# A change to a kernel

A Trainium2 kernel in raw Bass. Each change is traced through the code before it is run; then its result is given, and at the end why.

## The inputs

From the reference program:

~~~python
kernel_name = 'mk_gps_d1_gnn_r16_95bb1b'
~~~

The reference program's inputs, by name, type and shape:

~~~text
x: float32 [3125, 256]
src: int32 [100000]
dst: int32 [100000]
edge_attr_16: float32 [100000, 16]
L0_gnn_W_l: float32 [256, 256]
L0_gnn_b_l: float32 [256]
L0_gnn_W_r: float32 [256, 256]
L0_gnn_b_r: float32 [256]
L0_gnn_W_e: float32 [256, 16]
L0_gnn_att: float32 [4, 64]
L0_gnn_bias: float32 [256]
L0_mix_Wq: float32 [4, 256, 256]
L0_mix_Wk: float32 [4, 256, 256]
L0_mix_Wv: float32 [4, 256, 256]
L0_mix_Wo: float32 [4, 256, 256]
L0_mix_bo: float32 [4, 256]
L0_mix_ln1_g: float32 [4, 256]
L0_mix_ln1_b: float32 [4, 256]
L0_mix_W1: float32 [4, 256, 1024]
L0_mix_b1: float32 [4, 1024]
L0_mix_W2: float32 [4, 1024, 256]
L0_mix_b2: float32 [4, 256]
L0_mix_ln2_g: float32 [4, 256]
L0_mix_ln2_b: float32 [4, 256]
L0_ffn_Wr: float32 [256, 8]
L0_ffn_W1s: float32 [256, 1024]
L0_ffn_b1s: float32 [1024]
L0_ffn_W2s: float32 [1024, 256]
L0_ffn_b2s: float32 [256]
L0_ffn_W1p: float32 [8, 256, 1024]
L0_ffn_b1p: float32 [8, 1024]
L0_ffn_W2p: float32 [8, 1024, 256]
L0_ffn_b2p: float32 [8, 256]
~~~

## The kernel

This version passes the check below. Parts that the changes do not touch are left out, as marked.

~~~python
from contextlib import ExitStack
import numpy as np
import concourse.bass as bass
from concourse import mybir
F32 = mybir.dt.float32
I32 = mybir.dt.int32
U32 = mybir.dt.uint32
ALU = mybir.AluOpType
ACT = mybir.ActivationFunctionType
AX = mybir.AxisListType
N, D = 3125, 256
P = 125
NT = N // P
GT = 5
NG = NT // GT
# ... lines 16 to 21 left out
TE = 128
NTE = -(-E // TE)
NOWHERE = 1 << 20
WN = 112
NW = -(-N // WN)
GH = 4
HD = D // GH
GW = HD + 2
# ... lines 30 to 41 left out
ITEMS = 128 * CH
# ... lines 43 to 49 left out
WEIGH, SUM, ADD = 10, 11, 12
# ... lines 51 to 57 left out
EPS = 1e-5
# ... lines 59 to 74 left out
def layer_norm(v, s, tag, n, src, dst, st, mv, ve, rstd):
    v.sem_inc(s[tag + "_seen"], 1)
    for j in range(GT):
        v.bn_stats(st[:, j, :], src(j)).then_inc(s[tag + "_stats"], 1)
    v.wait_ge(s[tag + "_stats"], GT * n + GT)
    v.sem_inc(s[tag + "_seen"], 1)
    for j in range(GT):
        v.bn_aggr(mv[:, j, :], st[:, j, :]).then_inc(s[tag + "_aggr"], 1)
    v.wait_ge(s[tag + "_aggr"], GT * n + GT)
    v.tensor_scalar(ve[:, :], mv[:, :, 1], EPS, None, ALU.add).then_inc(s[tag + "_vareps"], 1)
    v.wait_ge(s[tag + "_rstd"], n + 1)
    for j in range(GT):
        v.tensor_scalar(dst(j), src(j), mv[:, j, 0:1], rstd[:, j:j + 1],
                        ALU.subtract, ALU.mult).then_inc(s[tag + "_out"], 1)
def rstd_side(p, s, tag, n, ve, rstd, mhalf):
    p.wait_ge(s[tag + "_vareps"], n + 1)
    p.tensor_tensor(rstd[:, :], ve[:, :], mhalf[:, :], ALU.pow).then_inc(s[tag + "_rstd"], 1)
def all_stats(v, s, tag, src, st, mv, ve, ready=None):
    for t in range(NT):
        if ready and t % GT == 0:
            ready(t // GT)
        v.bn_stats(st[:, t, :], src(t)).then_inc(s[tag + "_stats"], 1)
    v.wait_ge(s[tag + "_stats"], NT)
    for t in range(NT):
        v.bn_aggr(mv[:, t, :], st[:, t, :]).then_inc(s[tag + "_aggr"], 1)
    v.wait_ge(s[tag + "_aggr"], NT)
    v.tensor_scalar(ve[:, :], mv[:, :, 1], EPS, None, ALU.add).then_inc(s[tag + "_vareps"], 1)
    v.wait_ge(s[tag + "_rstd"], 1)
def normalised(v, s, tag, g, src, dst, mv, rstd):
    for t in range(g * GT, (g + 1) * GT):
        v.tensor_scalar(dst(t), src(t), mv[:, t, 0:1], rstd[:, t:t + 1], ALU.subtract, ALU.mult).then_inc(s[tag + "_out"], 1)
def row(x, g, j):
    return x[:, g * GT + j, :] if isinstance(g, int) else x[:, bass.ds(g * GT + j, 1), :].rearrange("p a d -> p (a d)")
def picked(a, l):
# ... lines 109 to 115 stand in the diff
        def ps(name, shape):
            return c.enter_context(nc.psum_tensor(name, shape, F32))
        KE = sb("m_ke", [P, NT, D])
        HT = sb("m_ht", [128, KC, N])
        H2 = sb("m_h2", [128, KC, GN])
        N2 = sb("m_n2", [P, GT, D])
        HID = sb("m_hid", [128, FC, GN])
        QE = sb("m_qe", [P, 2, GT, D])
        QH = HID[0:P, :, :].rearrange("p f n -> p (f n)")[:, 0:3 * GT * D].rearrange("p (g j d) -> p g j d", g=3, d=D)
        wqkv = sb("m_wqkv", [128, KC, 3 * D])
        wo = sb("m_wo", [128, KC, D])
        w1 = sb("m_w1", [128, KC, FF])
        w2 = sb("m_w2", [128, FC, D])
        ln2 = sb("m_ln2", [128, 2, KC])
        b1 = sb("m_b1", [128, FC])
        bias = sb("m_bias", [P, 2, D])
        ones = sb("m_ones", [128, 128])
        st = sb("m_st", [P, GT, 6])
        mv = sb("m_mv", [P, GT, 2])
# ... lines 135 to 144 stand in the diff
        qsum = sb("m_qsum", [P, NG, GT * MH])
        qrec = sb("m_qrec", [P, NG, GT * MH])
        KM = sb("m_kmax", [P, D])
        KG = sb("m_kgroup", [P, 2, D])
        KS = sb("m_ksum", [P, GT, D])
        KX = KS
        kcol = sb("m_kcol", [128, KC])
        kdiag = sb("m_kdiag", [128, KC, 128])
        KH = sb("m_kh", [128, KC, D])
        KB = sb("m_kb", [128, KC, D])
        CT = sb("m_ct", [128, KC, 128])
        rk = sb("m_rk", [128, KC])
        MO = sb("m_mo", [128, KC, D])
        pH = ps("m_pH", [128, 4, 512])
# ... lines 159 to 161 left out
        block = c.enter_context(nc.Block())
# ... lines 163 to 179 left out
        def _(sp):
            def load_ln1(l):
                sp.dma_start(ln1[:, 0, :], picked(w["ln1_g"], l)).then_inc(s["m_ln1_w"], 16)
                sp.dma_start(ln1[:, 1, :], picked(w["ln1_b"], l)).then_inc(s["m_ln1_w"], 16)
# ... lines 184 to 195 left out
            sp.sem_inc(s["m_ln1_w"], 32)
# ... lines 197 to 201 left out
                load_attn(l + 1)
                sp.wait_ge(s["m_o_out"], PER_O * l + PER_O + 2)
                load_ff(l + 1)
            sp.wait_ge(s["m_ksums"], DEPTH)
            sp.wait_ge(s["m_xx"], 16 * NG)
            for g in range(NG):
                tiles = slice(g * GT, (g + 1) * GT)
                sp.dma_start(KE[:, tiles, :], xx_d[:, tiles, :]).then_inc(s[f"m_whole{g}"], 16)
            for g in range(NG):
                sp.wait_ge(s[f"m_whole{g}"], 16)
        @block.gpsimd
        def _(p):
            p.memset(mhalf[:, :], -0.5).then_inc(s["m_const"], 1)
            p.memset(ones[:, :], 1.0).then_inc(s["m_const"], 1)
# ... lines 216 to 223 stand in the diff
                rows = slice(g * GN, (g + 1) * GN) if isinstance(g, int) else bass.ds(g * GN, GN)
                p.dma_start(parts[:, 0, :, :], group(x, g)).then_inc(s["m_parts"], 16)
                p.dma_start(parts[:, 1, :, :], group(xn_d, g)).then_inc(s["m_parts"], 16)
                p.dma_start(parts[:, 2, :, :], sums_d[rows, :].rearrange("(t p) d -> p t d", p=P)).then_inc(s["m_parts"], 16)
            def summed(g, n):
                p.wait_ge(s["m_parts"], 48 * n + 48)
                p.sem_inc(s["m_seen"], 1)
                p.tensor_tensor(parts[:, 0, :, :], parts[:, 0, :, :], parts[:, 1, :, :], ALU.add).then_inc(s["m_sum"], 1)
                p.wait_ge(s["m_sum"], 2 * n + 1)
                p.tensor_tensor(parts[:, 0, :, :], parts[:, 0, :, :], parts[:, 2, :, :], ALU.add).then_inc(s["m_sum"], 1)
                p.wait_ge(s["m_sum"], 2 * n + 2)
                p.sem_inc(s["m_seen"], 1)
                p.dma_start(group(xx_d, g), parts[:, 0, :, :]).then_inc(s["m_xx"], 16)
            parts_of(0)
            p.wait_ge(s["m_zero"], 1)
            p.dma_start(xg_d.rearrange("(c p) d -> p c d", p=128),
                        zero[:, :].unsqueeze(1).broadcast_to([128, xg_d.shape[0] // 128, D])).then_inc(s["m_zeroed"], 16)
            def rstd_of(n):
                rstd_side(p, s, "m_ln", n, ve, rstd, mhalf[:, 0:GT])
            def next_parts(g):
                p.wait_ge(s["m_xx"], 16 * g)
                p.sem_inc(s["m_seen"], 1)
# ... lines 246 to 280 left out
        def _(pe):
            def cols(g, j):
                return slice((g * GT + j) * P, (g * GT + j + 1) * P) if isinstance(g, int) else bass.ds((g * GT + j) * P, P)
            def transposes(n, src, ready, count, outs):
# ... lines 285 to 287 left out
                for k in range(KC):
                    for j in range(GT):
                        ins = pe.transpose(pT[:, GT * k + j, 0:P], src(j)[:, k * 128:(k + 1) * 128], ident[0:P, 0:P])
# ... lines 291 to 302 left out
            def context(l, g, first, last, q_turned):
                pe.wait_ge(s["m_kexp"], NG * l + g + 1)
                for j in range(GT):
                    f, e = first and j == 0, last and j == GT - 1
                    n_, k_ = row(KK, g, j), row(KE, g, j)
# ... lines 308 to 354 left out
            with pe.Fori(0, DEPTH) as l:
                def ln1_turned(g):
                    transposes(PER_T * l + FILL_LN1[g], lambda j: row(KK, g, j), "m_ln_out", 50 * l + LN1_DONE[g], PER_O * l)
                def q_turned(g):
                    transposes(PER_T * l + FILL_Q[g], lambda j: queries(g)[:, j, :], "m_qn", NG * l + g + 1, PER_O * l)
                def k_max_turned():
                    pe.wait_ge(s["m_kmax"], l + 1)
                    for k in range(KC):
                        ins = pe.transpose(pO0[:, k * 128:k * 128 + P], KM[:, k * 128:(k + 1) * 128], ident[0:P, 0:P])
# ... lines 364 to 408 left out
                    pe.wait_ge(s["m_o_out"], PER_O * l + m + 1)
                    pe.matmul(pO[m], CT[:, m, :], wo[:, m, :], start=True, stop=True).then_inc(s["m_o_full"], 1)
                pe.wait_ge(s["m_o_out"], PER_O * l + 4)
                attn_out(l, 0, OUT_FIRST, 0)
                attn_out(l, 1, OUT_ATTN(0), 1)
                transposes(T2(l, 0), lambda j: N2[:, j, :], "m_ln_out", 50 * l + 45, PER_O * l + OUT_ATTN(0) + GT)
                pe.wait_ge(s["m_ff_w"], 16 * FF_DMAS * l + 16 * FF_DMAS)
                for g in range(NG - 1):
                    if g:
                        attn_out(l, g + 1, OUT_ATTN(g), 1)
                    hidden(l, g)
                    transposes(T2(l, g + 1), lambda j: N2[:, j, :], "m_ln_out", 50 * l + 10 * g + 50, PER_O * l + OUT_ATTN(g) + GT)
                    mlp_out(l, g, OUT_MLP(g), 0)
                hidden(l, NG - 1)
# ... lines 423 to 428 stand in the diff
                        u = NT * n + g * GT + j
                        a.wait_ge(s["m_kq_full"], TILES * l + u + 1)
                        a.activation(queries(g)[:, j, :] if n else row(KE, g, j), pH[0:P, ROWS_OF(u), 0:D], ACT.Copy).then_inc(s["m_kq_act"], 1)
                def q_exp(g):
                    a.wait_ge(s["m_qless"], NG * l + g + 1)
                    a.activation(queries(g), queries(g), ACT.Exp, scale=QK_SCALE).then_inc(s["m_qexp"], 1)
                def k_exp(g):
                    a.wait_ge(s["m_ksub"], NG * l + g + 1)
                    kg = KE[:, g * GT:(g + 1) * GT, :]
                    a.activation(kg, kg, ACT.Exp, scale=QK_SCALE).then_inc(s["m_kexp"], 1)
                for g in range(NG):
                    rows_out(0, g, range(GT))
                rows_out(1, 0, range(GT))
                rows_out(1, 1, (0, 1, 2, 3))
# ... lines 443 to 471 left out
        def _(v):
            def norm(n, src, dst):
                layer_norm(v, s, "m_ln", n, src, dst, st, mv, ve, rstd)
# ... lines 475 to 486 left out
            def q_less(l, g):
# ... lines 488 to 490 left out
                v.tensor_tensor(by_heads(queries(g)), by_heads(queries(g)), qmax[:, :].unsqueeze(2).broadcast_to([P, GT * MH, MD]),
                                ALU.subtract).then_inc(s["m_qless"], 1)
# ... lines 493 to 513 left out
                v.wait_ge(s["m_qexp"], NG * l + g + 1)
                v.tensor_reduce(qsum[:, g, :], by_heads(queries(g)), AX.X, ALU.add).then_inc(s["m_qsum"], 1)
                v.wait_ge(s["m_qsum"], NG * l + g + 1)
                v.reciprocal(qrec[:, g, :], qsum[:, g, :]).then_inc(s["m_qrec"], 1)
            def add_rows(l, g, base, parity, which, n):
                x = XS[:, g * GT:(g + 1) * GT, :] if isinstance(g, int) else XS[:, bass.ds(g * GT, GT), :]
                v.tensor_tensor(x, x, bias[:, which, :].unsqueeze(1).broadcast_to([P, GT, D]), ALU.add).then_inc(s["m_biased"], 1)
                v.wait_ge(s["m_biased"], 2 * NG * l + n + 1)
                v.sem_inc(s["m_bias_seen"], 1)
                for j in range(GT):
                    v.wait_ge(s["m_o_full"], PER_O * l + base + j + 1)
                    x = row(XS, g, j)
                    v.tensor_tensor(x, x, pO[(j + parity) % 2][0:P, :], ALU.add).then_inc(s["m_o_out"], 1)
            def norm_after(l, g, n, base, dst):
                v.wait_ge(s["m_o_out"], PER_O * l + base + GT + 2)
# ... lines 529 to 554 stand in the diff
                    out_transposed(PER_T * l + FILL_LN1[g], group_cols(g), ln1)
                def q_out(g):
                    out_transposed(PER_T * l + FILL_Q[g], group_cols(g))
                def k_less(g):
                    if g == 0:
                        v.wait_ge(s["m_kmax_rows"], l + 1)
                        v.sem_inc(s["m_k_seen"], 1)
                    kg = KE[:, g * GT:(g + 1) * GT, :]
                    v.tensor_tensor(kg, kg, pO0[0:P, 256:512].unsqueeze(1).broadcast_to([P, GT, D]), ALU.subtract).then_inc(s["m_ksub"], 1)
                ln1_out(0)
                ln1_out(1)
                v.wait_ge(s["m_o_out"], PER_O * l + 2)
                norm(2 * NG * l, lambda j: row(XS, NG - 1, j), lambda j: row(KK, NG - 1, j))
                ln1_out(2)
                ln1_out(3)
# ... lines 570 to 579 left out
                for k in range(KC):
                    v.tensor_scalar(kdiag[:, k, :], ident[:, :], kcol[:, k:k + 1], None, ALU.mult).then_inc(s["m_kdiag"], 1)
# ... lines 582 to 602 left out
                for k in range(KC):
                    v.tensor_scalar(KB[:, k, :], pH[:, 2, 0:D], ln1[:, 1, k:k + 1], None, ALU.mult).then_inc(s["m_kb"], 1)
                v.wait_ge(s["m_moment"], l + 1)
                v.wait_ge(s["m_kb"], KC * l + KC)
                v.sem_inc(s["m_k_seen"], 1)
                for k in range(KC):
                    v.scalar_tensor_tensor(out=KH[:, k, :], in0=pH[:, k, 0:D], scalar=ln1[:, 0, k:k + 1], in1=KB[:, k, :],
# ... lines 610 to 626 left out
                def whole(g, base):
                    v.wait_ge(s["m_o_out"], PER_O * l + base + GT + 2)
                    v.wait_ge(s[f"m_whole{g}"], 16)
                    x, rest = XS[:, g * GT:(g + 1) * GT, :], KE[:, g * GT:(g + 1) * GT, :]
                    v.tensor_tensor(x, x, rest, ALU.add).then_inc(s["m_added"], 1)
                    v.wait_ge(s["m_added"], g + 1)
                def ln1_after(g):
                    if last:
                        whole(g, OUT_MLP(g))
                    norm_after(l, g, 10 * l + 2 * g + 3, OUT_MLP(g), lambda j: row(KK, g, j))
# ... lines 637 to 641 left out
                    out_transposed(T2(l, g + 1), to_h2, ln2)
                    add_rows(l, g, OUT_MLP(g), 0, 1, 2 * g + 2)
                ff_group(0, True)
                if last:
                    for g in range(1, NG - 1):
                        ff_group(g, False)
                else:
                    with v.Fori(1, NG - 1) as g:
                        ff_group(g, False)
                ln1_after(NG - 2)
                add_rows(l, NG - 1, OUT_LAST, 1, 1, 2 * NG - 1)
                if last:
                    whole(NG - 1, OUT_LAST)
                    norm(2 * NG * DEPTH, lambda j: row(XS, NG - 1, j), lambda j: row(KK, NG - 1, j))
# ... lines 656 to 662 stand in the diff
        def kept(name, shape, dt=F32):
            return keep.enter_context(nc.sbuf_tensor(name, shape, dt))
        XRW = kept("g_xr", [128, NW, GD])
        SRCX = kept("g_srcx", [TE, ITEMS], I32)
        DLX = kept("g_dlx", [TE, ITEMS])
        WP = kept("g_wp", [1, ITEMS // IG], I32)
        attx = kept("g_attx", [128, GD])
        we = kept("g_we", [ED, GD])
        bias = kept("g_bias", [WN, D])
        with ExitStack() as c:
            XL = c.enter_context(nc.sbuf_tensor("p_xl", [WN, NW, GD], F32))
            XT = c.enter_context(nc.sbuf_tensor("p_xt", [128, KC, NW * WN], F32))
            wlr = c.enter_context(nc.sbuf_tensor("p_wlr", [128, KC, 2, GD], F32))
            blr = c.enter_context(nc.sbuf_tensor("p_blr", [WN, 2, GD], F32))
            attb = c.enter_context(nc.sbuf_tensor("p_attb", [128, D], F32))
            st = c.enter_context(nc.sbuf_tensor("p_st", [P, NT, 6], F32))
            mv = c.enter_context(nc.sbuf_tensor("p_mv", [P, NT, 2], F32))
# ... lines 680 to 685 stand in the diff
                return c.enter_context(nc.sbuf_tensor(name, shape, dt))
            ends_i = sb("i_ends_i", [NW, 2, NTE], I32)
            below = sb("i_below", [NW, 2, NTE])
            wbase = sb("i_wbase", [NW, 2])
            counts = sb("i_counts", [NW, 2])
            nitems = sb("i_nitems", [NW, 1])
            evens = sb("i_evens", [NW, NTE // 2 + 1])
            wide = sb("i_wide", [NW, 2, 128])
            one28 = sb("i_one28", [NW, 128])
            upto = sb("i_upto", [NW, NW])
            inum = sb("i_inum", [128, CH])
            lane = sb("i_lane", [128, NW])
            tab = sb("i_tab", [128, 3, NW])
            shift = sb("i_shift", [128, NW])
# ... lines 700 to 724 left out
            pN = c.enter_context(nc.psum_tensor("i_pN", [128, 512], F32))
            pX = [pT[0:TE, 4 * n, :] for n in range(2)]
            block = c.enter_context(nc.Block())
            @block.sync
            def _(sp):
                def x_group(q):
                    sp.dma_start(XS[:, q * GT:(q + 1) * GT, :], x[:, q * GT:(q + 1) * GT, :]).then_inc(s[f"p_x{q}"], 16)
# ... lines 732 to 776 left out
            def _(a):
                def x_group(q):
                    a.dma_start(XS[:, q * GT:(q + 1) * GT, :], x[:, q * GT:(q + 1) * GT, :]).then_inc(s[f"p_x{q}"], 16)
# ... lines 780 to 785 left out
                for q in range(NG):
                    a.wait_ge(s["p_t_full"], q + 1)
                    for k in range(KC):
                        ins = a.activation(XT[:, k, q * GN:(q + 1) * GN].rearrange("p (j n) -> p j n", j=GT), pT[:, GT * k:GT * k + GT, 0:P], ACT.Copy)
                    ins.then_inc(s["p_t_out"], 1)
                    a.wait_ge(s["p_ln_out"], GT * q + GT)
                    a.dma_start(xn_d[:, q * GT:(q + 1) * GT, :], XS[:, q * GT:(q + 1) * GT, :]).then_inc(s["p_xn_d"], 16)
                    for w in range(READY[q], READY[q + 1]):
                        a.wait_ge(s["p_lr"], w + 1)
                        a.activation(XL[:, w, :], pP[0:WN, w % 4, 0:GD], ACT.Copy).then_inc(s["p_xl"], 1)
                a.wait_ge(s["i_ea"], 32)
                a.dma_start(eat_d[0:128, :], eaT[:, :]).then_inc(s["i_ea_out"], 16)
                a.dma_start(ea_d[0:128, :], ea[:, :]).then_inc(s["i_ea_out"], 16)
                for n in range(CH):
                    a.wait_ge(s["i_x"], CH + n + 1)
                    a.activation(DLX[:, n * 128:(n + 1) * 128], pX[(CH + n) % 2], ACT.Copy).then_inc(s["i_dl_out"], 1)
                a.wait_ge(s["i_ea_out"], 32)
                a.wait_ge(s["p_xn_d"], 16 * NG)
            @block.gpsimd
# ... lines 805 to 811 stand in the diff
                p.iota(lane[:, :], pattern=[[1, NW]], base=0, channel_multiplier=0, allow_small_or_imprecise_dtypes=True).then_inc(s["i_const"], 1)
                p.memset(edge[:, :], -1.0).then_inc(s["i_const"], 1)
                p.memset(one28[:, :], 1.0).then_inc(s["i_const"], 1)
                p.memset(beyond[:, :], NTE).then_inc(s["i_const"], 1)
                p.wait_ge(s["i_const"], 7)
                p.affine_select(out=upto[:, :], in_=one28[:, 0:NW], compare_op=ALU.is_ge, fill=0.0, base=0,
                                pattern=[[1, NW]], channel_multiplier=-1).then_inc(s["i_upto"], 1)
                def rstd_of(q):
                    p.wait_ge(s["p_ln_vareps"], q + 1)
                    p.tensor_tensor(rstd[:, q * GT:(q + 1) * GT], ve[:, q * GT:(q + 1) * GT], mhalf[:, 0:GT], ALU.pow).then_inc(s["p_ln_rstd"], 1)
                for q in range(3):
                    rstd_of(q)
                p.wait_ge(s["i_tile"], 1)
                for k in range(CH):
                    at = bass.IndirectOffsetOnAxis(ap=tile_i[:, k:k + 1], axis=0)
                    p.indirect_dma_start(out=src_i[:, k, :], out_offset=None, in_=g["src"], in_offset=at).then_inc(s["i_src" if k else "i_src0"], 16)
                    p.indirect_dma_start(out=dst_i[:, k, :], out_offset=None, in_=g["dst"], in_offset=at).then_inc(s["i_dst"], 16)
                    if k == 0:
# ... lines 830 to 835 stand in the diff
                p.wait_ge(s["i_x_out"], 1)
                p.wait_ge(s["p_t_full"], NG)
                p.wait_ge(s["p_xn_d"], 16 * NG)
                p.wait_ge(s["p_xl_d"], 16 * (NW // XW))
                for n in range(IG * EARLY):
                    p.indirect_dma_start(out=zone[:, n * GD:(n + 1) * GD], out_offset=None, in_=xl_d,
                                         in_offset=bass.IndirectOffsetOnAxis(ap=SRCX[:, n:n + 1], axis=0)).then_inc(s["g_early"], 16)
                p.wait_ge(s["g_early"], 16 * IG * EARLY)
            @block.tensor
            def _(pe):
                def window(n, w):
                    for k in range(KC):
                        ins = pe.matmul(pP[0:WN, w % 4, 0:GD], XT[:, k, w * WN:(w + 1) * WN], wlr[:, k, n, :], start=(k == 0), stop=(k == KC - 1))
                    ins.then_inc(s["p_lr"], 1)
                def index_turned(n):
# ... lines 851 to 855 left out
                    elif n == CH:
                        pe.wait_ge(s["i_dl"], 1)
                    if 2 <= n < CH + 2:
                        pe.wait_ge(s["i_x_out"], n - 1)
                    elif n >= CH + 2:
                        pe.wait_ge(s["i_dl_out"], n - CH - 1)
                    pe.transpose(pX[n % 2], (src_f if n < CH else dl)[:, n % CH, :], ident[:, :]).then_inc(s["i_x"], 1)
                for q in range(NG):
                    pe.wait_ge(s["p_ln_out"], GT * (q + 1))
                    if q:
                        pe.wait_ge(s["p_t_out"], q)
                    for k in range(KC):
                        for j in range(GT):
                            ins = pe.transpose(pT[:, GT * k + j, 0:P], XS[:, GT * q + j, k * 128:(k + 1) * 128], ident[0:P, 0:P])
                    ins.then_inc(s["p_t_full"], 1)
# ... lines 871 to 877 stand in the diff
                            pe.wait_ge(s["p_xl"], w - 3)
                        window(0, w)
                    if q == 0:
                        pe.wait_ge(s["i_wide"], 2)
                        pe.wait_ge(s["i_upto"], 1)
                        pe.matmul(pN[:, 0:NW], wide[:, 0, :], upto[:, :], start=True, stop=True)
                        pe.matmul(pN[:, NW:2 * NW], wide[:, 0, :], ident[0:NW, 0:NW], start=True, stop=True)
                        pe.matmul(pN[:, 2 * NW:3 * NW], wide[:, 1, :], ident[0:NW, 0:NW], start=True, stop=True).then_inc(s["i_tab"], 1)
                    elif q == 1:
                        pe.wait_ge(s["i_pair"], 2)
                        pe.transpose(pN[0:2 * CH, 128:256], pair[:, :, :].rearrange("p n c -> p (n c)"), ident[:, :]).then_inc(s["i_pair_turned"], 1)
                index_turned(0)
                for w in range(NW):
                    if w < 4:
# ... lines 892 to 897 left out
                    if w == ANY_TURN:
                        pe.wait_ge(s["i_any"], 2)
                        pe.transpose(pN[0:2 * CH, 0:128], anyb[:, :, :].rearrange("p n c -> p (n c)"), ident[:, :]).then_inc(s["i_any_turned"], 1)
            @block.vector
            def _(v):
# ... lines 903 to 914 left out
                def x_stats(q):
                    v.wait_ge(s[f"p_x{q}"], 16)
                    for t in range(q * GT, (q + 1) * GT):
                        v.bn_stats(st[:, t, :], XS[:, t, :]).then_inc(s["p_ln_stats"], 1)
                    v.wait_ge(s["p_ln_stats"], GT * q + GT)
                    for t in range(q * GT, (q + 1) * GT):
                        v.bn_aggr(mv[:, t, :], st[:, t, :]).then_inc(s["p_ln_aggr"], 1)
                    v.wait_ge(s["p_ln_aggr"], GT * q + GT)
                    v.tensor_scalar(ve[:, q * GT:(q + 1) * GT], mv[:, q * GT:(q + 1) * GT, 1], EPS, None, ALU.add).then_inc(s["p_ln_vareps"], 1)
                def x_norm(q):
                    v.wait_ge(s["p_ln_rstd"], q + 1)
                    normalised(v, s, "p_ln", q, lambda t: XS[:, t, :], lambda t: XS[:, t, :], mv, rstd)
# ... lines 927 to 937 left out
                then(v.tensor_tensor(nitems[:, :], counts[:, 0:1], counts[:, 1:2], ALU.subtract))
# ... lines 939 to 946 left out
                then(v.tensor_tensor(shift[:, :], tab[:, 2, :], tab[:, 0, :], ALU.subtract))
# ... lines 948 to 992 left out
                def between(w):
# ... lines 994 to 999 left out
                    elif w == 3:
                        v.wait_ge(s["i_next"], 1)
                        v.wait_ge(s["i_base"], 1)
                        v.tensor_tensor(dl[:, :, :], dst_f[:, :, :], base[:, :].unsqueeze(2).broadcast_to([128, CH, TE]), ALU.subtract).then_inc(s["i_dl"], 1)
# ... lines 1004 to 1033 left out
        with ExitStack() as mid:
            ACC = mid.enter_context(nc.sbuf_tensor("g_acc", [WN, NW, MW], F32))
            with ExitStack() as c:
                def sb(name, shape, dt=F32):
                    return c.enter_context(nc.sbuf_tensor(name, shape, dt))
# ... lines 1039 to 1056 left out
                OH = sb("b_oh", [TE, 2, IG, WN])
# ... lines 1058 to 1061 left out
                pS = c.enter_context(nc.psum_tensor("a_pS", [128, IG, 512], F32))
                pM = c.enter_context(nc.psum_tensor("b_pM", [128, 2, 512], F32))
                pA = c.enter_context(nc.psum_tensor("c_pA", [128, 512], F32))
                pY = c.enter_context(nc.psum_tensor("c_pY", [128, 512], F32))
                block = c.enter_context(nc.Block())
                TILES_AT, GATHER_AT, STORE_AT = 0, 2, 5
                def by_item(row):
                    return row.rearrange("p (h i) -> p h i", h=GH)
                def gathered(k):
                    if k < ZSLOTS:
                        return zone[:, k * IG * GD:(k + 1) * IG * GD].rearrange("p (i d) -> p i d", i=IG)
# ... lines 1073 to 1163 left out
                def _(p):
                    p.iota(node[:, :], pattern=[[0, 1]], base=0, channel_multiplier=1, allow_small_or_imprecise_dtypes=True).then_inc(s["a_const"], 1)
                    p.iota(nodes[:, :], pattern=[[1, WN]], base=0, channel_multiplier=0, allow_small_or_imprecise_dtypes=True).then_inc(s["a_const"], 1)
                    def slot(i, base, t):
                        if t == GATHER_AT:
                            p.wait_ge(s["s_tiles"], 16 * i + 16)
                            wait(p, "s_staged", 32 * i, 0)
                            p.sem_inc(s["a_seen"], 1)
# ... lines 1172 to 1174 left out
                        if t % BSTEPS == 0:
                            p.wait_ge(s[f"a_ix{t // BSTEPS}"], 16 * i + 16)
                            p.sem_inc(s["a_seen"], 1)
# ... lines 1178 to 1180 left out
                        p.sem_inc(s["a_seen"], 1)
                        for j in range(IG):
                            n = IG * (t % BSTEPS) + j
                            if j % 2 == 0:
                                wait(p, f"a_scored{j // 2}", base, t + 1 - AHEAD)
                                p.sem_inc(s["a_seen"], 1)
# ... lines 1187 to 1190 left out
                def _(pe):
                    def slot(i, base, t):
# ... lines 1193 to 1196 left out
                        def scores(h, ws):
                            wait(pe, f"a_gated{h}", base, t)
                            for j in (2 * h, 2 * h + 1):
                                o = pS[0:TE, j, 0:GD]
                                pe.matmul(o, lt[:, j, :], XRW[:, bass.ds(ws[h], 1), :].rearrange("p a d -> p (a d)"), start=True, stop=False)
                                ins = pe.matmul(o, ident[:, :], gathered(t)[:, j, :], start=False, stop=True)
# ... lines 1203 to 1218 left out
                        if tau == 0:
                            wait(pe, "a_alpha", base, t)
                            pe.transpose(pA[0:CP, 0:TE], AX_[:, par, :, :].rearrange("p h i -> p (h i)"), ident[:, :]).then_inc(s["c_turned"], 1)
                        elif tau == 3:
                            pe.wait_ge(s["c_p"], n)
                            pe.wait_ge(s["c_cl"], n)
                            for d in range(2):
                                ins = pe.transpose(pY[0:TE, 256 + d * CP:256 + (d + 1) * CP], PC[:, d, :], ident[0:CP, 0:CP])
# ... lines 1227 to 1242 left out
                        if tau == 0:
# ... lines 1244 to 1246 left out
                            eye = by_item(ident[0:CP, 0:CP])[:, :, 0:BI]
# ... lines 1248 to 1253 left out
                        if tau == 2:
                            pe.wait_ge(s["c_diff"], n)
                            pe.matmul(pA[0:1, 0:GH], FB[:, 0, 0:1], by_item(ident[0:CP, 0:CP])[:, :, 0], start=True, stop=True).then_inc(s["c_new"], 1)
                        elif tau == 4:
                            pe.wait_ge(s["c_fade"], n)
                            row = OH[0:1, (t - SUM) % 2, 0, :]
                            pe.matmul(pA[0:WN, 0:GH], row, fade[:, :], start=True, stop=False)
                            pe.matmul(pA[0:WN, 0:GH], row, minus[:, :], start=False, stop=True).then_inc(s["c_scale"], 1)
# ... lines 1262 to 1265 left out
                def _(a):
                    def slot(i, base, t):
                        tau, odd, n = chain_of(i, t)
                        par = 1 if odd else 0
                        if tau == 3:
                            a.wait_ge(s["c_back"], n)
                            a.activation(PCX[:, par, :, :, :].rearrange("p i h d -> p d h i"),
                                         pY[0:TE, 256:256 + 2 * CP].rearrange("p (d h i) -> p d h i", d=2, h=GH)[:, :, :, 0:BI], ACT.Copy).then_inc(s["c_pcx"], 1)
# ... lines 1274 to 1277 left out
                        if exists(base, t, -WEIGH):
# ... lines 1279 to 1282 left out
                            a.activation(m[:, :, 0:GD].rearrange("p i (h d) -> p i h d", h=GH)[:, :, :, HD:GW], of[:, first:first + IG, :, :], ACT.Copy)
                            for j in range(IG if exists(base, t, 0) else IG // 2):
                                for h in range(GH):
                                    part = slice(h * GW, h * GW + HD)
                                    ins = a.activation(m[:, j, part], gathered(ts)[:, j, part], ACT.Copy, scale=of[:, first + j, h, 0:1])
# ... lines 1288 to 1294 left out
                def _(v):
# ... lines 1296 to 1311 left out
                    def slot(i, base, t):
# ... lines 1313 to 1359 left out
                        elif tau == 2:
                            v.wait_ge(s["c_max"], n)
                            v.tensor_tensor(FB[:, 1, :], scores, FB[:, 0, :], ALU.subtract).then_inc(s["c_diff"], 1)
                        elif tau == 3:
                            v.wait_ge(s["c_new"], n)
                            v.tensor_tensor(fade[:, :], by_item(ST[0:1, 1 - par, 0, 0:CP])[:, :, BI], pA[0:1, 0:GH], ALU.subtract).then_inc(s["c_step"], 1)
# ... lines 1366 to 1379 left out
                        if tau == 1:
# ... lines 1381 to 1383 left out
                            v.sem_inc(s["c_seen"], 1)
# ... lines 1385 to 1409 left out
            with ExitStack() as c:
                def sb(name, shape, dt=F32):
                    return c.enter_context(nc.sbuf_tensor(name, shape, dt))
# ... lines 1413 to 1424 left out
                pL = c.enter_context(nc.psum_tensor("e_pL", [128, 2, 512], F32))
                pE = c.enter_context(nc.psum_tensor("e_pE", [128, 6, 512], F32))
# ... lines 1427 to 1430 left out
                block = c.enter_context(nc.Block())
# ... lines 1432 to 1435 left out
                def _(sp):
# ... lines 1437 to 1439 left out
                    for k, v1 in enumerate(ln1_of):
                        sp.dma_start(ln1[:, k, :], v1).then_inc(s["e_ln1"], 16)
                    for q in range(NG):
                        sp.dma_start(XS[:, q * GT:(q + 1) * GT, :], xn_d[:, q * GT:(q + 1) * GT, :]).then_inc(s["e_xs"], 16)
                    for n in range(4):
                        at = slice(n * QUARTER, (n + 1) * QUARTER)
                        sp.wait_ge(s["e_silu"], n + 1)
                        sp.dma_start(sums_d.rearrange("(w p) d -> p w d", p=WN)[:, at, :], S[:, at, :]).then_inc(s["e_stored"], 16)
# ... lines 1448 to 1451 left out
                def _(pe):
                    def turned(n):
                        if n >= 2:
                            pe.wait_ge(s["e_laT"], n - 1)
                        for i in range(LW):
                            ins = pe.transpose(pL[:, n % 2, i * WN:(i + 1) * WN], la[:, LW * n + i, :], ident[0:WN, 0:WN])
                        ins.then_inc(s["e_lt"], 1)
                    def sums(n):
# ... lines 1460 to 1463 left out
                        for i in range(EW):
# ... lines 1465 to 1467 left out
                            ins = pe.matmul(o, ident[0:WN, 0:WN], XL[:, w, :], start=False, stop=True)
# ... lines 1469 to 1478 left out
                def _(a):
                    a.activation(la[:, :, 0:WN], ident[0:WN, 0:WN].unsqueeze(1).broadcast_to([WN, NW, WN]), ACT.Copy).then_inc(s["e_eye"], 1)
                    for n in range(NW // LW):
                        a.wait_ge(s["e_lt"], n + 1)
                        a.activation(laT[:, n * LW * WN:(n + 1) * LW * WN], pL[:, n % 2, 0:LW * WN], ACT.Copy).then_inc(s["e_laT"], 1)
                    for n in range(2):
# ... lines 1485 to 1488 left out
                        for w in range(n * HALF, (n + 1) * HALF):
                            for h in range(GH):
                                part = slice(h * GW, h * GW + HD)
                                ins = a.activation(EO[:, w, part], XL[:, w, part], ACT.Copy, scale=e12[:, 1, w, h:h + 1])
# ... lines 1493 to 1499 left out
                def _(v):
# ... lines 1501 to 1519 left out
                    def gates(n):
# ... lines 1521 to 1523 left out
                        v.tensor_tensor(e12[:, 0, at, :], cmax[:, at, :], m[:, at, :], ALU.subtract)
                        v.tensor_tensor(e12[:, 1, at, :], own[:, at, :], m[:, at, :], ALU.subtract).then_inc(s["e_less"], 1)
# ... lines 1526 to 1559 left out
HB = BS // 2
HALF_BLOCKS = (2 * N + EXPERTS * (HB - 1)) // HB
# ... lines 1562 to 1568 left out
def experts(nc, s, XS, NR, ident, w, out, xg_d, y_d):
    with ExitStack() as c:
        def sb(name, shape, dt=F32):
            return c.enter_context(nc.sbuf_tensor(name, shape, dt))
        def ps(name, shape):
            return c.enter_context(nc.psum_tensor(name, shape, F32))
# ... lines 1575 to 1606 left out
        before = room[:, :].rearrange("p (b e) -> p b e", e=EXPERTS)
# ... lines 1608 to 1628 left out
        block = c.enter_context(nc.Block())
# ... lines 1630 to 1646 left out
        def _(sp):
# ... lines 1648 to 1650 left out
            def free(G):
                sp.wait_ge(s["f_gelu"], FC * G - FC + 4)
                sp.sem_inc(s["f_seen"], 1)
            def load_b2(b, h):
                e = sp.value_load(table[0:1, 0, (slice(b, b + 1) if isinstance(b, int) else bass.ds(b, 1))], min_val=0, max_val=EXPERTS - 1)
                sp.wait_ge(s["f_drained"], 2 * (FIRST + b))
                sp.sem_inc(s["f_seen"], 1)
# ... lines 1658 to 1680 left out
            for g in range(NG):
                sp.wait_ge(s["f_done"], 2 * GT * (g + 1))
                sp.dma_start(rows[:, g * GT:(g + 1) * GT, :], XS[:, g * GT:(g + 1) * GT, :]).then_inc(s["f_stored"], 16)
            sp.wait_ge(s["f_stored"], 16 * NG)
        @block.gpsimd
        def _(p):
# ... lines 1687 to 1702 left out
            for t in range(NT):
                for k in range(2):
                    p.indirect_dma_start(out=xg_d, out_offset=bass.IndirectOffsetOnAxis(ap=posi[:, k, t:t + 1], axis=0),
# ... lines 1706 to 1715 left out
            def fetch(b, h):
                p.wait_ge(s["f_xgt"], b + 1)
                p.dma_start(tiles(XG, b, h), at(xg_d, b)).then_inc(s[f"f_xg{h}"], 16)
# ... lines 1719 to 1739 left out
        def _(pe):
# ... lines 1741 to 1748 left out
            for g in range(NG):
                if g:
                    pe.wait_ge(s["f_t_out"], g)
                for k in range(KC):
                    for j in range(GT):
                        ins = pe.transpose(pL[:, GT * k + j, 0:P], NR[:, GT * g + j, k * 128:(k + 1) * 128], ident[0:P, 0:P])
# ... lines 1755 to 1791 left out
            def turn(b, h):
                pe.wait_ge(s["f_xgt"], b + 1)
                pe.wait_ge(s[f"f_xg{h}"], (8 * b + 16) if h == 0 else (8 * b + 8))
                for k in range(KC):
                    for r in range(1 if single(b) else 2):
                        ins = pe.transpose(pT[:, h, (2 * k + r) * 128:(2 * k + r + 1) * 128],
                                           XG[:, h, r, k * 128:(k + 1) * 128], ident[:, :])
# ... lines 1799 to 1853 left out
        def _(v):
# ... lines 1855 to 1859 left out
            v.sem_inc(s["f_gelu"], 4)
            v.sem_inc(s["f_drained"], 2)
            v.sem_inc(s["f_xgt"], 2)
# ... lines 1863 to 1874 left out
            v.tensor_tensor(rw[:, :, :], logits, spread(rmax[:, :]), ALU.subtract).then_inc(s["f_lsub"], 1)
# ... lines 1876 to 1906 left out
            v.tensor_tensor(rank[:, :, :], upto[:, :, :], tot[:, :, :], ALU.subtract)
            v.tensor_scalar(limit[:, :], nb[:, 1, :], float(BS), None, ALU.mult)
            v.tensor_tensor(odd[:, :], nb[:, 0, :], nb[:, 1, :], ALU.subtract)
# ... lines 1910 to 1912 left out
            v.tensor_tensor(base[:, :], nbi[:, :], nb[:, 1, :], ALU.subtract)
# ... lines 1914 to 1916 left out
            then(v.tensor_tensor(jump[:, :], oddi[:, :], odd[:, :], ALU.subtract))
# ... lines 1918 to 1922 left out
            then(v.tensor_tensor(jump[:, :], jump[:, :], limit[:, :], ALU.subtract))
# ... lines 1924 to 1932 left out
            v.tensor_scalar(left[:, :], jnum[:, :], spill[:, 0:1], None, ALU.subtract)
# ... lines 1934 to 1938 left out
            then(v.tensor_tensor(eo[:, :], eo[:, :], eb[:, 0, PAIRS:BLOCKS], ALU.subtract))
# ... lines 1940 to 1945 left out
            then(v.tensor_tensor(XS[:, :, :], XS[:, :, :], b2s[:, :].unsqueeze(1).broadcast_to([P, NT, D]), ALU.add))
# ... lines 1947 to 1954 left out
            def unit_rows(u):
                G = unit_step(u)
                for j, t in enumerate(tiles_of(u)):
                    v.wait_ge(s["f_rows"], 2 * G + j + 1)
                    v.tensor_tensor(XS[:, t, :], XS[:, t, :], pO[0:P, j, 0:D], ALU.add).then_inc(s["f_drained"], 1)
# ... lines 1960 to 1984 left out
            def combine(g):
                v.wait_ge(s[f"f_mine{g}"], 32 * GT)
                for k, rows in enumerate((NR, Y1)):
                    for t in range(g * GT, (g + 1) * GT):
                        v.scalar_tensor_tensor(out=XS[:, t, :], in0=rows[:, t, :], scalar=gate[:, k, t:t + 1], in1=XS[:, t, :],
# ... lines 1990 to 1998 left out
def gps_layer(nc, a, out):
    with ExitStack() as c:
        zone = c.enter_context(nc.sbuf_tensor("XS", [128, NT * D], F32))
        XS = zone[0:P, :].rearrange("p (t d) -> p t d", d=D)
        ident = c.enter_context(nc.sbuf_tensor("ident", [128, 128], F32))
        dram = lambda n, shape, dt=F32: nc.dram_tensor(n, shape, dt).ap()
        xn_d, xx_d = dram("xn_d", (P, NT, D)), dram("xx_d", (P, NT, D))
        sums_d = dram("sums_d", (NW * WN, D))
        scratch = {"key": dram("key_d", (ITEMS * TE + 2,)), "dl": dram("dl_d", (ITEMS, TE)),
                   "eat": dram("eat_d", (STAGED, ED * TE)), "ea": dram("ea_d", (STAGED, ED * TE)), "tl": dram("tl_d", (STAGED,), I32),
                   "xl": dram("xl_d", (NW * WN, GD)), "wl": dram("wl_d", (ITEMS,), I32),
                   "breaks": dram("breaks_d", (ITEMS, 2 * TE)), "any": dram("any_d", (2, ITEMS))}
        xg_d, y_d = dram("xg_d", (HALF_BLOCKS * HB, D)), dram("y_d", (HALF_BLOCKS * HB, D))
        s = Names(nc)
        with nc.Block() as block:
            @block.gpsimd
            def _(p):
                p.memset(ident[:, :], 0.0).then_inc(s["const"], 1)
                p.wait_ge(s["const"], 1)
                p.affine_select(out=ident[:, :], in_=ident[:, :], compare_op=ALU.not_equal, fill=1.0, base=0,
                                pattern=[[-1, 128]], channel_multiplier=1).then_inc(s["const"], 1)
                p.wait_ge(s["const"], 2)
        part = lambda prefix: {n[len(prefix):]: v for n, v in a.items() if n.startswith(prefix)}
# ... lines 2022 to 2032 stand in the diff
        s.give_back()
def laid_out(inputs):
    a = {n: np.asarray(v) for n, v in inputs.items()}
    tiles = NTE + 1
    spare = tiles * TE - E
    ea = np.pad(a["edge_attr_16"], ((0, spare), (0, 0))).reshape(tiles, TE, ED)
    src = np.pad(a["src"], (0, spare)).reshape(tiles, TE)
    dst = np.pad(a["dst"], (0, spare), constant_values=NOWHERE).reshape(tiles, TE)
    d = {"x": a["x"].reshape(NT, P, D).transpose(1, 0, 2), "gnn_src": src, "gnn_dst": dst, "gnn_dstT": dst.T, "gnn_ea": ea.reshape(tiles, -1),
         "gnn_eaT": ea.transpose(0, 2, 1).reshape(tiles, -1)}
    d["gnn_W_eT"] = a["L0_gnn_W_e"].T
    for n in ("att", "bias"):
        d[f"gnn_{n}"] = a[f"L0_gnn_{n}"]
    def wide(v):
# ... lines 2047 to 2053 left out
    for n in ("Wq", "Wk", "Wv", "Wo", "bo", "W1", "W2", "b2"):
        d[f"mix_{n}"] = a[f"L0_mix_{n}"]
    for n in ("ln1_g", "ln1_b", "b1", "ln2_g", "ln2_b"):
        d[f"mix_{n}"] = columns(a[f"L0_mix_{n}"])
# ... lines 2058 to 2073 left out
~~~

## The check

Each version is built for the chip and then run in the instruction-level simulator with its race detector on. The run must end, and the outputs must be finite and agree with the reference within bounds. A version can fail by a data race, a semaphore race, a deadlock, NaN or inf, wrong values, a read of memory that it has not written, or a refusal by the build. The simulator fills memory that was never written with NaN and refuses most reads of bytes that still belong to an earlier tile.

## Change 1, to the kernel above

~~~diff
--- before.py
+++ after.py
@@ -109,7 +109,7 @@
     if isinstance(l, int):
         return a[l]
     return a[bass.ds(l, 1)].rearrange("a b c -> (a b) c" if len(a.shape) == 3 else "a b -> (a b)")
-def mixer(nc, s, XS, KK, ident, w, xg_d, x, xn_d, sums_d, xx_d, ln1):
+def mixer(nc, s, XS, KK, ident, w, xg_d, x, xn_d, sums_d, xx_d, ln1, scale0):
     with ExitStack() as c:
         def sb(name, shape, dt=F32):
             return c.enter_context(nc.sbuf_tensor(name, shape, dt))
@@ -135,10 +135,6 @@
         ve = sb("m_ve", [P, GT])
         rstd = sb("m_rstd", [P, GT])
         mhalf = sb("m_mhalf", [P, NT])
-        st0 = sb("m_st0", [P, NG - 1, GT, 6])
-        mv0 = sb("m_mv0", [P, NG - 1, GT, 2])
-        ve0 = sb("m_ve0", [P, NG - 1, GT])
-        rstd0 = sb("m_rstd0", [P, NG - 1, GT])
         zero = sb("m_zero", [128, D])
         parts = sb("m_parts", [P, 3, GT, D])
         qmax = sb("m_qmax", [P, GT * MH])
@@ -216,8 +212,6 @@
             p.memset(CT[:, :, :], 0.0).then_inc(s["m_const"], 1)
             p.memset(zero[:, :], 0.0).then_inc(s["m_zero"], 1)
             p.wait_ge(s["m_const"], 3)
-            for g in range(NG - 1):
-                rstd_side(p, s, "m_ln0", g, ve0[:, g, :], rstd0[:, g, :], mhalf[:, 0:GT])
             def group(a, g):
                 return a[:, g * GT:(g + 1) * GT, :] if isinstance(g, int) else a[:, bass.ds(g * GT, GT), :]
             def parts_of(g):
@@ -423,6 +417,8 @@
                 mlp_out(l, NG - 1, OUT_LAST, 1)
         @block.scalar
         def _(a):
+            for t in range(2 * GT, 4 * GT):
+                a.activation(KK[:, t, :], XS[:, t, :], ACT.Copy, scale=scale0[:, t:t + 1]).then_inc(s["m_first_out"], 1)
             with a.Fori(0, DEPTH) as l:
                 def rows_out(n, g, tiles):
                     for j in tiles:
@@ -529,26 +525,18 @@
                 norm(n, lambda j: row(XS, g, j), dst)
             for name, k in (("m_t_out", 1), ("m_o_out", 2), ("m_gelu", 2)):
                 v.sem_inc(s[name], k)
-            def first_stats(g):
-                for j in range(GT):
-                    v.bn_stats(st0[:, g, j, :], XS[:, g * GT + j, :]).then_inc(s["m_ln0_stats"], 1)
-                v.wait_ge(s["m_ln0_stats"], GT * g + GT)
-                for j in range(GT):
-                    v.bn_aggr(mv0[:, g, j, :], st0[:, g, j, :]).then_inc(s["m_ln0_aggr"], 1)
-                v.wait_ge(s["m_ln0_aggr"], GT * g + GT)
-                v.tensor_scalar(ve0[:, g, :], mv0[:, g, :, 1], EPS, None, ALU.add).then_inc(s["m_ln0_vareps"], 1)
-            def first_norm(g):
-                v.wait_ge(s["m_ln0_rstd"], g + 1)
+            for g in range(2):
                 if g:
+                    v.wait_ge(s["m_ln_out"], GT)
                     v.sem_inc(s["m_ln_out"], GT)
                 for j in range(GT):
-                    v.tensor_scalar(row(KK, g, j), XS[:, g * GT + j, :], mv0[:, g, j, 0:1], rstd0[:, g, j:j + 1],
-                                    ALU.subtract, ALU.mult).then_inc(s["m_ln_out"], 1)
-            first_stats(0)
-            for g in range(1, NG - 1):
-                first_stats(g)
-                first_norm(g - 1)
-            first_norm(NG - 2)
+                    t = g * GT + j
+                    v.tensor_scalar(KK[:, t, :], XS[:, t, :], scale0[:, t:t + 1], None, ALU.mult).then_inc(s["m_ln_out"], 1)
+            v.wait_ge(s["m_ln_out"], 3 * GT)
+            v.wait_ge(s["m_first_out"], GT)
+            v.sem_inc(s["m_ln_out"], 2 * GT)
+            v.wait_ge(s["m_first_out"], 2 * GT)
+            v.sem_inc(s["m_ln_out"], 2 * GT)
             def layer(l, last):
                 v.wait_ge(s["m_ln1_w"], 32 * l + 32)
                 def ln1_out(g):
@@ -656,7 +644,7 @@
             with v.Fori(0, DEPTH - 1) as l:
                 layer(l, False)
             layer(DEPTH - 1, True)
-def graph_attention(nc, s, zone, XS, ident, x, xn_d, g, sums_d, scratch, ln1, ln1_of):
+def graph_attention(nc, s, zone, XS, ident, x, xn_d, g, sums_d, scratch, ln1, ln1_of, scale0):
     key_d, dl_d, eat_d, ea_d, xl_d, wl_d, tl_d, breaks_d, any_d = (scratch[n] for n in ("key", "dl", "eat", "ea", "xl", "wl", "tl", "breaks", "any"))
     by_head = lambda a: a.rearrange("p (h d) -> p h d", h=GH)
     with ExitStack() as keep:
@@ -680,6 +668,7 @@
             ve = c.enter_context(nc.sbuf_tensor("p_ve", [P, NT], F32))
             rstd = c.enter_context(nc.sbuf_tensor("p_rstd", [P, NT], F32))
             mhalf = c.enter_context(nc.sbuf_tensor("p_mhalf", [P, NT], F32))
+            eps0 = c.enter_context(nc.sbuf_tensor("p_eps0", [P, NT], F32))
             pT = c.enter_context(nc.psum_tensor("p_pT", [128, 12, 128], F32))
             pP = c.enter_context(nc.psum_tensor("p_pP", [128, 4, 512], F32))
             def sb(name, shape, dt=F32):
@@ -805,7 +794,8 @@
             def _(p):
                 p.memset(mhalf[:, :], -0.5).then_inc(s["p_const"], 1)
                 p.memset(XT[:, :, N:], 0.0).then_inc(s["p_const"], 1)
-                p.wait_ge(s["p_const"], 2)
+                p.memset(eps0[:, :], EPS).then_inc(s["p_const"], 1)
+                p.wait_ge(s["p_const"], 3)
                 p.iota(wbase[:, :], pattern=[[WN, 2]], base=0, channel_multiplier=WN, allow_small_or_imprecise_dtypes=True).then_inc(s["i_const"], 1)
                 p.iota(evens[:, :], pattern=[[2, NTE // 2 + 1]], base=0, channel_multiplier=0, allow_small_or_imprecise_dtypes=True).then_inc(s["i_const"], 1)
                 p.iota(inum[:, :], pattern=[[128, CH]], base=0, channel_multiplier=1, allow_small_or_imprecise_dtypes=True).then_inc(s["i_const"], 1)
@@ -830,6 +820,15 @@
                         rstd_of(3)
                     elif k == 2:
                         rstd_of(4)
+                p.wait_ge(s["p_ln_rstd"], NG)
+                for n in range(2):
+                    if n:
+                        p.wait_ge(s["p_scale0"], n)
+                    p.tensor_tensor(scale0[:, :], scale0[:, :] if n else mv[:, :, 1], rstd[:, :], ALU.mult).then_inc(s["p_scale0"], 1)
+                p.wait_ge(s["p_scale0"], 2)
+                p.tensor_tensor(scale0[:, :], scale0[:, :], eps0[:, :], ALU.add).then_inc(s["p_scale0"], 1)
+                p.wait_ge(s["p_scale0"], 3)
+                p.tensor_tensor(scale0[:, :], scale0[:, :], mhalf[:, :], ALU.pow).then_inc(s["p_scale0"], 1)
                 at = bass.IndirectOffsetOnAxis(ap=tile_i[:, 0:1], axis=0)
                 p.indirect_dma_start(out=eaT[:, :], out_offset=None, in_=g["eaT"], in_offset=at).then_inc(s["i_ea"], 16)
                 p.indirect_dma_start(out=ea[:, :], out_offset=None, in_=g["ea"], in_offset=at).then_inc(s["i_ea"], 16)
@@ -871,7 +870,7 @@
                     if q == 0:
                         pe.wait_ge(s["p_linear"], 1)
                     elif q == NG - 1:
-                        pe.wait_ge(s["p_const"], 2)
+                        pe.wait_ge(s["p_const"], 3)
                     pe.wait_ge(s["p_t_out"], q + 1)
                     for w in range(READY[q], READY[q + 1]):
                         if w >= 4:
@@ -2022,11 +2021,12 @@
         s.give_back()
         s = Names(nc)
         ln1 = c.enter_context(nc.sbuf_tensor("m_ln1", [128, 2, KC], F32))
-        graph_attention(nc, s, zone, XS, ident, a["x"], xn_d, part("gnn_"), sums_d, scratch, ln1, (a["mix_ln1_g"][0], a["mix_ln1_b"][0]))
+        scale0 = c.enter_context(nc.sbuf_tensor("m_scale0", [P, NT], F32))
+        graph_attention(nc, s, zone, XS, ident, a["x"], xn_d, part("gnn_"), sums_d, scratch, ln1, (a["mix_ln1_g"][0], a["mix_ln1_b"][0]), scale0)
         s.give_back()
         normed = c.enter_context(nc.sbuf_tensor("normed", [P, NT, D], F32))
         s = Names(nc)
-        mixer(nc, s, XS, normed, ident, part("mix_"), xg_d, a["x"], xn_d, sums_d, xx_d, ln1)
+        mixer(nc, s, XS, normed, ident, part("mix_"), xg_d, a["x"], xn_d, sums_d, xx_d, ln1, scale0)
         s.give_back()
         s = Names(nc)
         experts(nc, s, XS, normed, ident, part("ffn_"), out, xg_d, y_d)
~~~

### Trace

1. Hunks in order.
   - The `mixer` signature gains `scale0`.
   - `m_st0`, `m_mv0`, `m_ve0` and `m_rstd0` are removed.
   - gpsimd loses its four `rstd_side(... "m_ln0" ...)` calls.
   - Scalar gains ten Copy activations, XS to KK, t = 10..19, on `m_first_out`.
   - Vector replaces `first_stats`/`first_norm` with ten `tensor_scalar` for t = 0..9, plus waits and `sem_inc`s on `m_ln_out`.
   - The `graph_attention` signature gains `scale0`.
   - `p_eps0` [125, 25] is added, with a third memset on `p_const`; two waits go from 2 to 3.
   - gpsimd gains four `tensor_tensor` into `scale0` on `p_scale0`.
   - `m_scale0` [125, 25] is allocated beside `ln1`, and the calls pass it.

2. Arithmetic. XS at mixer entry is reloaded from `xn_d`, which holds (x - mean) * rstd with rstd = (var + EPS)^-0.5. Its mean is zero up to rounding and its variance is var * rstd². The gpsimd chain gives n=0: `mv[:, :, 1]` * rstd; n=1: times rstd; then + `eps0`; then pow `mhalf` = -0.5. That is (var·rstd² + EPS)^-0.5, the second norm's rstd. Dropping the mean subtraction costs only rounding. Values match.

3. Are the chain's inputs ready? `rstd_of(q)` waits `p_ln_vareps >= q + 1`. Vector issues that `tensor_scalar` only after `v.wait_ge(s["p_ln_aggr"], GT * q + GT)`, so `mv` of group q is complete. gpsimd runs rstd_of for 0..2, 3 and 4, and `p.wait_ge(s["p_ln_rstd"], NG)` asks for 5. NG = 25/5 = 5, which is exact. After group 4 no printed line writes `mv`. `mhalf` and `eps0` are covered by `p.wait_ge(s["p_const"], 3)`. No cycle arises: vector's stats do not need `scale0`.

4. In-place chain on gpsimd. The Trainium skill's Bass page says that same-engine waits are often required, so waits matter. Count: the n=0 increment gives 1; `wait 1` stands before n=1; that gives 2; `wait 2` stands before the add; that gives 3; `wait 3` stands before the pow; that gives 4. Every RAW and WAW on `scale0` has its wait.

5. Nobody waits for `p_scale0` = 4. Can the mixer read before the pow lands, or `give_back` meet a late increment? The write is in an early block of `graph_attention`, and several `nc.Block()` regions follow. The unchanged code leans on the same boundary: vector's last act in `layer(DEPTH - 1, True)` is `norm(2 * NG * DEPTH, ...)` into KK with `m_ln_out`, with no printed wait after it, and `experts` then transposes NR on PE. That version passes, so compute finished in a block is ordered before the next. The pow has several such boundaries behind it.

6. `p_const`. The three increments come from gpsimd memsets. PE's `wait 3` before windows of q = 4 covers the XT tail whichever memset finishes last. A wait in the unprinted lines cannot be checked. The memsets wait on nothing, so 3 is always reached.

7. Operand rules. GpSimd operands are all SBUF, fp32, [125, 25]; `mv[:, :, 1]` is a stride-2 view of equal shape. `ALU.pow` is already used on this engine. Activation Copy with a per-partition `scale=` AP occurs in the e phase, and `tensor_scalar(..., None, ALU.mult)` with a column scalar occurs for `kdiag`. All are legal.

8. `m_ln_out` counts. Before: 5, then (5 + 5) three times, giving 15, 25, 35. Now: g=0 gives 5. g=1: `wait 5`, `sem_inc 5` gives 10, five more give 15. Then `wait 15`, `wait m_first_out >= 5`, `sem_inc 10` gives 25. Then `wait m_first_out >= 10`, `sem_inc 10` gives 35. The group-4 norm then reaches 40 and the first N2 reaches 45, agreeing with `50 * l + 45` in PE. `LN1_DONE` is not printed, but the cumulative values after each group are unchanged.

9. `sem_inc` runs on the sequencer and can overtake pending engine work. Can it satisfy PE early? The one for g=1 is behind `wait 5`, so threshold 5 needs all of group 0. The step to 25 comes after 15 is complete and after five scalar tiles have finished (t = 10..14). The step to 35 comes after t = 15..19. At 15, PE reads group 1, complete because 10 plus five completions are needed. No threshold is met with its tiles outstanding.

10. Cross-engine access to KK and XS. Scalar writes KK groups 2 and 3 while vector writes 0 and 1: disjoint. PE reads groups 2 and 3 through scalar, `m_first_out`, vector, `m_ln_out`. Vector later changes XS groups 2 and 3 in `add_rows` and rewrites KK in `ln1_after`; both follow `v.wait_ge(s["m_first_out"], 2 * GT)` in program order, which closes the WAR against scalar's reads. KK group 4 is written by the layer's own `norm`, as before.

11. Loop start. Does scalar's prologue block anything? It needs nothing inside the block, so vector's waits at 5 and 10 always resolve before the Fori. PE waits for `m_ln_out` and vector for scalar, and scalar waits for nobody: no cycle.

12. Waits lost with the removed block. Vector formerly waited `m_ln0_rstd`, which lay after gpsimd's `m_const` wait of 3 and ordered vector behind the memsets of `mhalf`, `ones` and `CT`. Now vector first meets gpsimd at the layer's first `norm`, where `layer_norm` waits `m_ln_rstd >= 1`. gpsimd issues that after `p.wait_ge(s["m_const"], 3)`, and the `norm` stands before `k_less`. CT and the key softmax sums are used only after `m_kexp`, which follows `m_ksub` from `k_less`. So vector, scalar and PE are again behind the memsets by the time they touch CT, on the lines printed. `zero` has its own wait.

13. Space. The mixer loses 480 + 160 + 80 + 80 = 800 bytes per partition and gains 100. The attention phases gain 100 or 200, experts 100. The totals cannot be formed; the growth is small. Semaphores: mixer trades four names for one, attention adds one.

14. Weighing. No fault was found. The riskiest access is scalar's write of KK groups 2 and 3 read by PE, closed by `v.wait_ge(s["m_first_out"], ...)` before each `sem_inc(2 * GT)`. Next comes the unwaited final pow, closed by block boundaries. What remains is hidden lines, such as another `p_const` wait or a full SBUF phase. A pass is expected.

Verdict before the run: it passes the check (chance of passing: 87 in 100).

### Result

The version passed the check. It also gave the right result on a Trainium2 chip.

## Why change 1 passed

A near version failed with a semaphore race:

~~~text
SemaphoreRace: PE (I-13367) waits for semaphore $124 m_ln_out >= 5, which can be met by DVE (I-8080) (incremented it to 1), DVE (I-8081) (incremented it to 2), DVE (I-8082) (incremented it to 3), DVE (I-8083) (incremented it to 4), DVE (I-8084) (incremented it to 5) and also by DVE (I-8080) (incremented it to 1), DVE (I-8081) (incremented it to 2), DVE (I-8082) (incremented it to 3), DVE (I-8083) (incremented it to 4), DVE (I-8084) (incremented it to 5), DVE (I-8085) (incremented it to 10), DVE (I-8086) (incremented it to 11), DVE (I-8087) (incremented it to 12), DVE (I-8088) (incremented it to 13), DVE (I-8089) (incremented it to 14): on hardware the wait may pass after either.
~~~

From that version to this one:

~~~diff
--- before.py
+++ after.py
@@ -528,4 +528,5 @@
             for g in range(2):
                 if g:
+                    v.wait_ge(s["m_ln_out"], GT)
                     v.sem_inc(s["m_ln_out"], GT)
                 for j in range(GT):
~~~

The easiest place to break is the `g == 1` trip, where vector runs `v.sem_inc(s["m_ln_out"], GT)` behind the five `tensor_scalar` of group 0. PE waits for `m_ln_out >= 5`. The Trainium skill's PSUM page says that the sequencer waits only until earlier instructions are dispatched. The bare increment could therefore supply 5 while group 0 is still being written, and PE would transpose unfinished KK tiles.

`v.wait_ge(s["m_ln_out"], GT)` keeps it right: the increment starts only once all five completions are in. The near version differs in that line alone. In its message DVE I-8080 to I-8084 take the semaphore to 5, I-8085 lifts it to 10 (likely the `sem_inc`), and I-8086 to I-8089 reach 14 (likely the first four tiles of group 1). The same wait for 5 can be met by either set.

The later increments have guards too: waits for 15 and for `m_first_out` 5, then 10, before the counts become 25 and 35. The deciding rule, that an increment which a wait did not count, and by which the wait can also be met, must be ordered after the wait or after the increments that the wait counted, fits the message. The values also hold, since `xn_d` has a mean of zero up to rounding and variance var·rstd².

The trace in hindsight. The forecast was right. Step 9 decided it: the `sem_inc` for g=1 "is behind `wait 5`, so threshold 5 needs all of group 0", which is exactly the line missing from the near version. Step 14 puts scalar's write of groups 2 and 3 first as the risk, while the near run failed at the group 0 threshold. The counts 5, 10, 15, 25, 35, 40, 45 and the 800 bytes removed recount correctly. Steps 8 and 9 rested on the unprinted `LN1_DONE`, step 12 partly on unprinted uses of `CT`, and step 5 inferred the block boundary from passing code. The pass settles for the checker the doubts about `p_const`, space and the unwaited pow; the chip run gave right values but proves no ordering.

To carry over. When completion increments and a bare `sem_inc` on one engine feed the same semaphore, check that the engine waits for all the earlier completions, or runs an explicit drain, before the `sem_inc`, or that the `sem_inc` is ordered after the other engine's wait, so that another engine's lower threshold can be met only once the tiles are finished.
